# A change to a kernel

A Trainium2 kernel in raw Bass. Each change is traced through the code before it is run; then its result is given, and at the end why.

## The inputs

The reference program's inputs, by name, type and shape:

~~~text
x: float32 [4, 256, 128]
ctx_1024: float32 [4, 256, 128]
mask_1x1xSxS2_ik0: int32 [1, 1, 256, 256]
mask_BxS2_bk0: bool [4, 256]
L0_xattn_w_q: float32 [128, 128]
L0_xattn_b_q: float32 [128]
L0_xattn_w_k: float32 [128, 128]
L0_xattn_b_k: float32 [128]
L0_xattn_w_v: float32 [128, 128]
L0_xattn_b_v: float32 [128]
L0_xattn_w_o: float32 [128, 128]
L0_xattn_b_o: float32 [128]
L0_ffn_classifier_weight: float32 [40, 128]
L0_ffn_e_score_correction_bias: float32 [40]
L0_ffn_gate_up_proj: float32 [40, 128, 128]
L0_ffn_down_proj: float32 [32, 128, 64]
L1_xattn_Wq: float32 [128, 128]
L1_xattn_bq: float32 [128]
L1_xattn_Wk: float32 [128, 128]
L1_xattn_bk: float32 [128]
L1_xattn_Wo: float32 [128, 128]
L1_xattn_bo: float32 [128]
L1_ffn_scale: float32 [128]
L1_ffn_centroids: float32 [8, 128]
L1_ffn_up_w: float32 [8, 128, 512]
L1_ffn_down_w: float32 [8, 256, 128]
~~~

## The kernel

This version passes the check below. Parts that the changes do not touch are left out, as marked.

~~~python
import math
from contextlib import ExitStack
import numpy as np
import concourse.bass as bass
from concourse import mybir
F32 = mybir.dt.float32
F32R = mybir.dt.float32r
BF16 = mybir.dt.bfloat16
I32 = mybir.dt.int32
U8 = mybir.dt.uint8
ALU = mybir.AluOpType
ACT = mybir.ActivationFunctionType
AX = mybir.AxisListType
P = 128
B, S, D = 4, 256, 128
T = B * S
TILES = T // P
QT = S // P
H0, DK = 16, 8
PAIRS = H0 // 2
QUADS = H0 // 4
VW = DK + 1
E_ROUTED, E_ZERO, TOP_K, ROUTE_SCALE = 32, 8, 6, 2.5
E_ALL = E_ROUTED + E_ZERO
E1 = 8
UNITS = 16
CHUNK = UNITS * P
GROUPS, GT = 2, 512
MASKED = -float(2 ** 30)
W_PARTS = 3
# ... lines 31 to 39 stand in the diff
SM = {}
_at = 0
# ... lines 42 to 50 left out
def misc_uses():
# ... lines 52 to 54 left out
    for stage in (0, 1):
        for g in range(GROUPS):
            for u in range(UNITS):
                uses += [t for t in unit_tasks(stage, g, u) if t[0] in MISC_READER]
# ... lines 59 to 65 stand in the diff
}
PREP = {"norm0": 8, "kproj": 9, "xT": 9, "qproj": 10, "vproj": 12}
TAIL = {"ctx0": 0, "ctx1": 0, "ctxT": 1, "oproj": 2, "norm": 4, "xT2": 5, "logits": 6, "route": 7, "route1": 8,
# ... lines 69 to 71 left out
def slot_tasks(s):
    tasks = []
    if s == 0:
# ... lines 75 to 87 stand in the diff
def unit_tasks(stage, g, u):
    tasks = []
# ... lines 90 to 97 left out
def misc_index(task):
    return misc_uses().index(task)
def misc_reads(task):
    uses = misc_uses()
    k = uses.index(task)
    return sum(1 for t in uses[:k + 1] if MISC_READER[t[0]] == MISC_READER[task[0]])
def build(nc, x, ctx_t, ctx_tok, mask_q, mask_k, pad, small, rows, experts, ident, rope, sel, out):
    with ExitStack() as ctx:
        def sb(name, shape, dt=F32):
            return ctx.enter_context(nc.sbuf_tensor(name, shape, dt))
# ... lines 108 to 114 stand in the diff
        xres = sb("xres", [P, 2, QT, D])
        stats = sb("stats", [P, 2, QT, 6])
# ... lines 117 to 120 left out
        half = sb("half", [P, 2, QT])
        id32 = sb("id32", [P, P])
        id16 = sb("id16", [P, P], BF16)
# ... lines 124 to 126 left out
        maskb = sb("maskb", [P, 2, QT, S], BF16)
# ... lines 128 to 130 left out
        ones = sb("ones", [P, P])
        padneg = sb("padneg", [P, B, S], BF16)
        seln = sb("seln", [P, UNITS, P], BF16)
        ctxT = sb("ctxT", [P, T])
        ctxk = sb("ctxk", [P, TILES, D])
        xnT = sb("xnT", [P, 2, S])
        early = sb("early", [P, 6144])
        probs = early[:, 0:4096].rearrange("p (n r k q) -> p n r k q", n=4, r=2, k=QT)
        rot = early[:, 4096:6144].rearrange("p (n t i q) -> p n t i q", n=2, t=2, i=2)
        qk = sb("qk", [P, 2, S])
# ... lines 141 to 151 stand in the diff
        ctxn = sb("ctxn", [P, 2, QT, D])
        pad8 = ctxn[:, 0, :, :].rearrange("p t d -> p (t d)").bitcast(U8)
        ctxnT = sb("ctxnT", [P, 2, S])
        rt_neg = sb("rt_neg", [P, QT])
# ... lines 156 to 173 left out
        sg = early[:, 0:1024].rearrange("p (n t) -> p n t", n=2)
        h32 = early[:, 1024:2048].rearrange("p (n t) -> p n t", n=2)
# ... lines 176 to 185 left out
        c2 = sb("c2", [P, 3, E1])
# ... lines 187 to 189 left out
        d_mr = rt_mr[:, :, :].rearrange("p t e -> p (t e)")[:, 0:GT // P * 16].rearrange("p (t c) -> p t c", c=16)
        d_oh = rt_ws
# ... lines 192 to 203 stand in the diff
        consts_ready, masks_ready, norm_stats, normed = (sem(n) for n in ("consts_ready", "masks_ready", "norm_stats", "normed"))
        maxes_read = sem("maxes_read")
# ... lines 206 to 212 stand in the diff
            sem(n) for n in ("rstd_ready", "qks_ready", "pool_consts", "wsplit", "lo_ready", "acc4_ready"))
        exps_done, pv_evicted, act_exp_rt, silu_ready, hi_ready, y_evicted, whi_ready, xsq_done, qhi_ready = (
            sem(n) for n in ("exps_done", "pv_evicted", "act_exp_rt", "silu_ready", "hi_ready", "y_evicted",
                             "whi_ready", "xsq_done", "qhi_ready"))
        notfull_done, scores_max, scores_exp, pv_done, gates_done, wb_done, y_done = (
            sem(n) for n in ("notfull_done", "scores_max", "scores_exp", "pv_done", "gates_done", "wb_done", "y_done"))
# ... lines 219 to 226 left out
        def small_w(name):
# ... lines 228 to 239 stand in the diff
        LN_ORDER = [(0, 0), (0, 1)]
        for s in range(SLOTS):
            for name, b in slot_tasks(s):
# ... lines 243 to 253 left out
        def _(sp):
# ... lines 255 to 258 left out
            sp.dma_start(id32[:, :], ident).then_inc(in_ident, 16)
            sp.dma_start(sm[:, 0:SMALL_QK], small[:, 0:SMALL_QK]).then_inc(in_qkw, 16)
            sp.dma_start(ctxT[:, 0:S], ctx_t[:, 0:S]).then_inc(in_ctx0, 16)
            sp.dma_start(ropet[:, 2:4, :], rope[:, 2:4, :]).then_inc(in_ropek, 16)
            sp.dma_start(maskq_i[:, 0, :, :], mask_q).then_inc(in_mask, 16)
            sp.dma_start(maskq_i[:, 1, :, :], mask_k).then_inc(in_mask, 16)
            sp.dma_start(ropet[:, 0:2, :], rope[:, 0:2, :]).then_inc(in_rope, 16)
            x_batches(1, 2, in_x1)
            sp.dma_start(ctxT[:, S:T], ctx_t[:, S:T]).then_inc(in_ctx, 16)
            sp.dma_start(sm[:, SMALL_QK:SMALL], small[:, SMALL_QK:SMALL]).then_inc(in_small, 16)
            sp.dma_start(rowb[:, :], rows.to_broadcast([P, ROWS])).then_inc(in_rows, 16)
            def late_loads():
                x_batches(2, B, in_xrest)
                sp.dma_start(sg[:, :, :], sel[:, 0:1024]).then_inc(in_late, 16)
                sp.dma_start(h32[:, :, :], sel[:, 1024:2048]).then_inc(in_late, 16)
                sp.dma_start(pad8, pad.to_broadcast([P, T])).then_inc(in_pad, 16)
# ... lines 275 to 320 stand in the diff
                             acc[:, 4 * g:4 * g + 4, :]).then_inc(out_done, 16)
            sp.wait_ge(out_done, 16 * GROUPS)
        @block.gpsimd
        def _(pool):
            own = [0]
            def then(ins):
                own[0] += 1
                ins.then_inc(pool_self, 1)
                pool.wait_ge(pool_self, own[0])
            nc.gpsimd.memset(half[:, :, :], -0.5)
# ... lines 331 to 341 stand in the diff
                nc.gpsimd.tensor_tensor(rstd[:, at, :], veps[:, at, :], half[:, 0, :], ALU.pow).then_inc(rstd_ready, 1)
            def inv_sqrt_group(n):
                pool.wait_ge(norm_stats, n + 1)
                then(nc.gpsimd.tensor_scalar_add(veps[:, :, :], mv[:, :, :, 1], LN_EPS))
                nc.gpsimd.tensor_tensor(rstd[:, :, :], veps[:, :, :], half[:, :, :], ALU.pow).then_inc(rstd_ready, 1)
            def rms_factor(b):
                pool.wait_ge(norm_stats, ln_index(3, b) + 1)
                then(nc.gpsimd.tensor_scalar(rms[:, 0, :, :], mv[:, :, :, 1], 1.0 + RMS_EPS, LN_EPS * RMS_EPS, ALU.mult, ALU.add))
                nc.gpsimd.tensor_tensor(rms[:, 1, :, :], rms[:, 0, :, :], half[:, :, :], ALU.pow).then_inc(rms_ready, 1)
            def skip_shift(b):
                pool.wait_ge(rstd_ready, ln_index(3, b) + 1)
                then(nc.gpsimd.tensor_scalar(rms[:, 2, :, :], mv[:, :, :, 0], -1.0, None, ALU.mult))
                nc.gpsimd.tensor_tensor(rms[:, 2, :, :], rms[:, 2, :, :], rstd[:, :, :], ALU.mult).then_inc(shift_ready, 1)
            def split_qk(b, t):
                pool.wait_ge(qhi_ready, 2 * b + 2 - t)
                nc.gpsimd.tensor_tensor(qks[:, b % 2, t, 1, :], qk[:, t, :], qks[:, b % 2, t, 0, :].bitcast(F32),
                                        ALU.subtract).then_inc(qks_ready, 1)
# ... lines 359 to 368 left out
            def split_weights(i):
# ... lines 370 to 372 left out
                src = raw[:, (i // 2) % 2, 512 * (q % 2):512 * (q % 2 + 1)]
                nc.gpsimd.tensor_tensor(ws[:, 1, :], src, ws[:, 0, :].bitcast(F32), ALU.subtract).then_inc(wsplit, 1)
# ... lines 375 to 383 stand in the diff
                    if (name, b) == ("qproj", 0):
                        inv_sqrt(1, 1)
                    if name == "vproj" and 2 <= b + 1 < B:
# ... lines 387 to 395 left out
            for stage in (0, 1):
                for g in range(GROUPS):
                    for u in range(UNITS):
                        n = n_unit
                        for name, b in unit_tasks(stage, g, u):
# ... lines 401 to 411 left out
                            if name == "ohT":
                                pool.wait_ge(skip_normed, 2 * (b + 1))
                                nc.gpsimd.tensor_tensor(acc[:, 4 * b:4 * b + 4, :],
                                                        xres[:, :, :, :].rearrange("p a t d -> p (a t) d"),
                                                        xn[:, :, :, :].rearrange("p a t d -> p (a t) d"),
                                                        ALU.add).then_inc(acc4_ready, 1)
# ... lines 418 to 425 left out
                        n_unit += 1
        @block.scalar
        def _(act):
            def unpack_selectors():
                act.wait_ge(in_late, 48)
                nc.scalar.copy(seln[:, 0:8, :], sg[:, :, :].rearrange("p a (b n) -> p (a b) n", n=P))
                nc.scalar.copy(seln[:, 8:16, :], h32[:, :, :].rearrange("p a (b n) -> p (a b) n", n=P)).then_inc(act_self, 1)
                act.wait_ge(act_self, 1)
            def split_weights(i):
                c, q = i // 4, i % 4
                if q % 2 == 0:
# ... lines 437 to 442 left out
                if i == 12:
                    act.wait_ge(scores_exp, A_SLOTS)
# ... lines 445 to 447 left out
                src = raw[:, (i // 2) % 2, 512 * (q % 2):512 * (q % 2 + 1)]
                nc.scalar.copy(ws[:, 0, :], src).then_inc(whi_ready, 1)
            def evict(task, dst, src, bias=None):
                act.wait_ge(misc_full, misc_index(task) + 1)
                if bias is None:
                    nc.scalar.copy(dst, src).then_inc(misc_act, 1)
                else:
                    nc.scalar.activation(dst, src, ACT.Identity, bias=bias).then_inc(misc_act, 1)
            def misc_task(name, b):
                task = (name, b)
                m = misc_bank(task) if name in MISC_READER else None
                if name == "xT":
                    evict(task, xnT[:, b % 2, :], m[:, 0:S])
                elif name in ("qproj", "kproj"):
# ... lines 462 to 469 stand in the diff
                    act.wait_ge(misc_dve, misc_reads(task))
# ... lines 471 to 480 left out
                elif name in ("s1", "s1_"):
# ... lines 482 to 486 left out
                    last.then_inc(misc_act, 1)
# ... lines 488 to 498 left out
                elif name == "xT4":
                    act.wait_ge(misc_dve, misc_reads(task))
                    nc.scalar.copy(xs[:, 0, GT * b:GT * (b + 1)], cls32[:, :, :].rearrange("p a q -> p (a q)"))
# ... lines 502 to 525 stand in the diff
                if s == PAIRS:
# ... lines 527 to 529 left out
            def hidden_high(n):
# ... lines 531 to 533 left out
                nc.scalar.copy(hs(n)[:, 0, :], h32[:, n % 2, :]).then_inc(hi_ready, 1)
            wi = 12
            for n in range(4 * UNITS):
# ... lines 537 to 540 left out
                nc.scalar.activation(sg[:, n % 2, :], psum[:, n % 2, :], ACT.Silu).then_inc(silu_ready, 1)
# ... lines 542 to 559 left out
        def _(dve):
            own = [0]
            def then(ins):
                own[0] += 1
                ins.then_inc(dve_self, 1)
                dve.wait_ge(dve_self, own[0])
# ... lines 566 to 618 left out
            def misc_task(name, b):
# ... lines 620 to 625 left out
                if name in ("qproj", "kproj"):
# ... lines 627 to 629 left out
                    nc.vector.scalar_tensor_tensor(rot[:, b % 2, t, 1, :], m[:, S:2 * S], small_w(names[1]),
                                                   ropet[:, 2 * t + 1, :], ALU.add,
                                                   ALU.mult).then_inc(misc_dve, 1)
                    dve.wait_ge(misc_dve, misc_reads(task))
                    if b >= 1:
                        dve.wait_ge(qks_ready, 2 * b - t)
# ... lines 636 to 641 left out
                elif name == "vproj":
                    if b >= 3:
                        dve.wait_ge(pv_done, QUADS * (b - 2))
                    for k in range(QT):
                        last = nc.vector.tensor_tensor(
                            vheads[:, b % 3, k, :, 0:DK], m[:, D * k:D * (k + 1)].rearrange("p (h d) -> p h d", d=DK),
                            rowb[:, ROW_BV:ROW_BV + D].rearrange("p (h d) -> p h d", d=DK), ALU.add)
                    last.then_inc(misc_dve, 1)
# ... lines 650 to 657 stand in the diff
                    v = m.rearrange("p (h c) -> p h c", c=32)
                    then(nc.vector.reciprocal(rden[:, t, :], v[:, :, DK]))
                    nc.vector.tensor_tensor(ctxn[:, b % 2, t, :].rearrange("p (h d) -> p h d", d=DK), v[:, :, 0:DK],
                                            rden[:, t, :].unsqueeze(2).to_broadcast([P, H0, DK]),
                                            ALU.mult).then_inc(misc_dve, 1)
                elif name == "oproj":
                    then(nc.vector.tensor_tensor(x_in[:, 2 * b:2 * b + 2, :], x_in[:, 2 * b:2 * b + 2, :],
                                                 rowb[:, ROW_BO:ROW_BO + D].unsqueeze(1).to_broadcast([P, QT, D]), ALU.add))
                    nc.vector.tensor_tensor(xres[:, b % 2, :, :], x_in[:, 2 * b:2 * b + 2, :],
                                            m[:, 0:QT * D].rearrange("p (t d) -> p t d", t=QT), ALU.add).then_inc(misc_dve, 1)
                    dve.wait_ge(misc_dve, misc_reads(task))
# ... lines 669 to 761 left out
                elif name == "dist":
# ... lines 763 to 776 left out
                    last.then_inc(misc_dve, 1)
                elif name == "final":
                    nc.vector.tensor_tensor(acc[:, 4 * b:4 * b + 4, :], acc[:, 4 * b:4 * b + 4, :],
                                            m.rearrange("p (t d) -> p t d", t=4), ALU.add).then_inc(misc_dve, 1)
# ... lines 781 to 787 stand in the diff
                                dve.wait_ge(in_qkw, 16)
                                dve.wait_ge(in_ropek, 16)
                            if task == ("qproj", 0):
# ... lines 791 to 796 left out
                            if task == ("xT", 1):
                                norm_end(1, x_in[:, QT:2 * QT, :])
# ... lines 799 to 812 stand in the diff
                            norm_end(ln_index(0, b), x_in[:, QT * b:QT * (b + 1), :])
# ... lines 814 to 822 stand in the diff
                nc.vector.tensor_tensor(sg[:, n % 2, :], sg[:, n % 2, :], psum[:, 2 + n % 2, :],
                                        ALU.mult).then_inc(up_read, 1)
# ... lines 825 to 828 left out
                nc.vector.tensor_tensor(h32[:, n % 2, :], sg[:, n % 2, :], psum[:, 4, :],
                                        ALU.mult).then_inc(hidden_ready, 1)
                for name, b in unit_tasks(stage, g, u):
                    misc_task(name, b)
                if n >= LOW_ON_DVE:
                    dve.wait_ge(hi_ready, n + 1)
                    nc.vector.tensor_tensor(hs(n)[:, 1, :], h32[:, n % 2, :], hs(n)[:, 0, :].bitcast(F32),
                                            ALU.subtract).then_inc(last_lo_ready, 1)
            misc_task("final", GROUPS - 1)
        @block.tensor
        def _(pe):
# ... lines 840 to 846 left out
            def mm(o, w, r, start=True, stop=True):
                return nc.tensor.matmul(o, w, r, start=start, stop=stop, skip_group_check=True)
# ... lines 849 to 852 left out
            def misc_task(name, b):
# ... lines 854 to 866 left out
                elif name == "qproj":
                    pe.wait_ge(misc_act, misc_reads(("xT", b)))
# ... lines 869 to 875 left out
                elif name == "vproj":
                    pe.wait_ge(in_small, 16)
                    for k in range(QT):
# ... lines 879 to 889 stand in the diff
                    pe.wait_ge(misc_dve, misc_reads(("ctx1", b)))
                    for t in range(QT):
                        last = nc.tensor.transpose(m[:, P * t:P * (t + 1)], ctxn[:, b % 2, t, :], id32[:, :])
                elif name == "oproj":
                    pe.wait_ge(misc_act, misc_reads(("ctxT", b)))
# ... lines 895 to 901 left out
                elif name == "logits":
                    pe.wait_ge(misc_dve, misc_reads(("xT2", b)))
# ... lines 904 to 957 left out
                elif name == "ohT":
                    pe.wait_ge(misc_dve, misc_reads(("dist", b)))
                    for t in range(4):
                        last = nc.tensor.transpose(m[0:W_PARTS * E_ROUTED, P * t:P * (t + 1)], d_oh[:, t // 2, t % 2, :], id32[:, :])
                last.then_inc(misc_full, 1)
            for task in slot_tasks(0):
                misc_task(*task)
                if task == ("qproj", 0):
                    pe.wait_ge(masks_ready, 1)
                    pe.wait_ge(pool_consts, 1)
                    for t in range(QT):
                        last = mm(psum[:, BANK_NOTFULL, P * t:P * (t + 1)], ones[:, :], iddiag[:, t, :])
                    last.then_inc(notfull_done, 1)
# ... lines 971 to 1033 stand in the diff
                pe.wait_ge(hi_ready, n + 1)
                if n < LOW_ON_DVE:
                    pe.wait_ge(lo_ready, n + 1)
                else:
                    pe.wait_ge(last_lo_ready, n - LOW_ON_DVE + 1)
                if n == 2 * UNITS + UNITS // 2:
                    pe.wait_ge(wsplit, 24)
# ... lines 1041 to 1047 stand in the diff
            for n in range(4 * UNITS):
                stage, g, u = n // (2 * UNITS), (n // UNITS) % 2, n % UNITS
                w = ws0 if stage == 0 else ws1
                toks = slice(GT * g, GT * (g + 1))
                if u == 0:
                    if stage == 0:
                        pe.wait_ge(misc_dve, misc_reads(("xT2", 2 * g + 1)))
# ... lines 1055 to 1061 stand in the diff
                        pe.wait_ge(wsplit, 22)
                cols = slice(P * u, P * (u + 1))
# ... lines 1064 to 1066 left out
                split3(psum[:, 2 + n % 2, :], w[:, 1, 0, cols], w[:, 1, 1, cols], xs[:, 0, toks], xs[:, 1, toks],
                       True, True).then_inc(gates_done, 1)
                if n >= DOWN_LAG:
# ... lines 1070 to 1077 stand in the diff
                    mm(psum[:, 4, :], seln[:, u, :], wT[:, toks]).then_inc(wb_done, 1)
                for task in unit_tasks(stage, g, u):
                    misc_task(*task)
# ... lines 1081 to 1083 left out
def rope_tables():
    inv = (1.0 / 10000.0 ** (np.arange(0, DK, 2, dtype=np.float32) / DK)).astype(np.float32)
    f = np.arange(S, dtype=np.float32)[None, :] * np.concatenate([inv, inv])[:, None]
# ... lines 1087 to 1093 stand in the diff
        for e in range(2):
            for i in range(W_PARTS):
                m[E_ROUTED * i + 2 * u + e, u, 64 * e:64 * (e + 1)] = 1.0
    return m.reshape(P, UNITS * P)
def kernel(x, ctx_1024, mask_1x1xSxS2_ik0, mask_BxS2_bk0, L0_xattn_w_q, L0_xattn_b_q, L0_xattn_w_k, L0_xattn_b_k,
# ... lines 1099 to 1101 left out
           L1_ffn_down_w):
    import concourse.bacc as bacc
# ... lines 1104 to 1110 stand in the diff
    small = np.concatenate([
        bq[plain][:, None], bq[turned][:, None], bk[plain][:, None], bk[turned][:, None], wq[plain].T, wq[turned].T,
# ... lines 1113 to 1124 left out
        a(L1_ffn_down_w).reshape(UNITS, P, D).transpose(1, 0, 2).reshape(P, CHUNK)], axis=1)
# ... lines 1126 to 1138 left out
~~~

## The check

Each version is built for the chip and then run in the instruction-level simulator with its race detector on. The run must end, and the outputs must be finite and agree with the reference within bounds. A version can fail by a data race, a semaphore race, a deadlock, NaN or inf, wrong values, a read of memory that it has not written, or a refusal by the build. The simulator fills memory that was never written with NaN and refuses most reads of bytes that still belong to an earlier tile.

## Change 1, to the kernel above

~~~diff
--- before.py
+++ after.py
@@ -31,9 +31,10 @@
 NEG = -3.0e38
 TAKEN = 3.0e38
 LN_EPS, RMS_EPS = 1e-5, 1e-6
-LAG = 3
+HEADS = 2 * B * PAIRS
+A_RING = 3
 A_SLOTS = B * PAIRS
-B_START = PAIRS + LAG
+B_START = 7
 SLOTS = A_SLOTS + B_START + 1
 DOWN_LAG = 3
 LOW_ON_DVE = 4 * UNITS - 1
@@ -59,7 +60,7 @@
     uses += [("final", GROUPS - 1)]
     return uses
 MISC_READER = {
-    "xT": "act", "qproj": "dve", "kproj": "dve", "vproj": "dve", "maxT": "dve", "ctx0": "dve",
+    "xT": "act", "qproj": "dve", "kproj": "dve", "vproj": "dve", "maxT": "act", "csum": "dve", "ctx0": "dve",
     "ctx1": "dve", "ctxT": "act", "oproj": "dve", "xT2": "dve", "logits": "dve", "wT": "dve", "yT": "dve",
     "k1proj": "act", "xT3": "act", "q1": "act", "s1": "act", "s1_": "act", "pT": "act", "pT_": "act", "pv1": "act",
     "oproj1": "dve", "xT4": "dve", "dist": "dve", "ohT": "dve", "final": "dve",
@@ -75,13 +76,15 @@
         return [("kproj", 0), ("xT", 0), ("qproj", 0), ("kproj", 1), ("xT", 1), ("qproj", 1), ("vproj", 0)]
     if s == PAIRS - 1:
         tasks.append(("vproj", 1))
+    if s == PAIRS + 2:
+        tasks.append(("csum", 0))
     for b in range(B):
         for name, at in PREP.items():
             if b > 1 and s == PAIRS * (b - 2) + at:
                 tasks.append((name, b))
-        if s == PAIRS * (b + 1) - 1:
-            tasks.insert(0, ("maxT", b))
         tasks += tail_tasks(s, b)
+    if s % (PAIRS // 2) == 0 and s // (PAIRS // 2) <= 2 * B:
+        tasks.append(("maxT", s // (PAIRS // 2) - 1))
     return tasks
 def tail_tasks(s, b):
     return [(name, b) for name, at in TAIL.items() if s == PAIRS * b + B_START + PAIRS + 1 + at]
@@ -108,7 +111,7 @@
         def sem(name):
             return ctx.enter_context(nc.semaphore(name))
         psum = ctx.enter_context(nc.psum_tensor("psum", [P, 8, 512], F32))
-        qk_scratch = nc.dram_tensor("qk_scratch", [B, 2, 2, 2, DK * PAIRS, S], F32, kind="Internal").ap()
+        qk_scratch = nc.dram_tensor("qk_scratch", [B, 2, 2, P, S], F32, kind="Internal").ap()
         x_in = sb("x_in", [P, TILES, D])
         acc = x_in
         xn = sb("xn", [P, 2, QT, D])
@@ -141,11 +144,11 @@
         parts = sb("parts", [P, 2048], F32R)
         qks = parts[:, :].rearrange("p (n t l q) -> p n t l q", n=2, t=2, l=2)
         big = sb("big", [P, 6 * CHUNK], F32R)
-        stacks = big[:, :].rearrange("p (t b j q) -> p t b j q", t=2, b=3, j=PAIRS)
+        stacks = big[:, 0:2 * B * QUADS * S].rearrange("p (t b j q) -> p t b j q", t=2, b=B, j=QUADS)
         vaug = sb("vaug", [P, 3, QT, VW * H0 + 32 - VW])
         vheads = vaug[:, :, :, 0:VW * H0].rearrange("p b k (h c) -> p b k h c", c=VW)
-        rowmax = sb("rowmax", [P, 2, QT, 16])
-        maxrow = sb("maxrow", [16, 2, S], F32R)
+        negmax = sb("negmax", [P, 2, QT, QUADS, 4])
+        maxrow = sb("maxrow", [4, 2, 2 * S], F32R)
         pvT = sb("pvT", [P, QUADS, S])
         maskq_i = pvT[:, :, :].bitcast(I32).rearrange("p (m t) k -> p m t k", m=2)
         rden = sb("rden", [P, 2, H0])
@@ -192,12 +195,11 @@
         in_x, in_x1, in_xrest, in_ctx0, in_ctx, in_qkw, in_small, in_ident, in_rope, in_ropek, in_mask, in_rows, in_pad, in_late = (
             sem(n) for n in ("in_x", "in_x1", "in_xrest", "in_ctx0", "in_ctx", "in_qkw", "in_small", "in_ident", "in_rope", "in_ropek",
                              "in_mask", "in_rows", "in_pad", "in_late"))
-        ones_rows = sem("ones_rows")
         in_raw = [sem(f"in_raw{i}") for i in range(12)]
         scratch_k = [sem(f"scratch_k{b}") for b in range(B)]
         scratch_q = [sem(f"scratch_q{b}") for b in range(B)]
         stack_in = [sem(f"stack_in{b}") for b in range(B)]
-        maxrow_in = [sem(f"maxrow_in{b}") for b in range(B)]
+        maxrow_in = [sem(f"maxrow_in{b}_{i}") for b in range(B) for i in range(2)]
         out_done = sem("out_done")
         dve_self, pool_self, act_self = sem("dve_self"), sem("pool_self"), sem("act_self")
         misc_full, misc_dve, misc_act = sem("misc_full"), sem("misc_dve"), sem("misc_act")
@@ -206,7 +208,7 @@
         hidden_ready, up_read, nm1_ready, dve_consts, qk_ready, xlo_ready, routed, x4_ready = (
             sem(n) for n in ("hidden_ready", "up_read", "nm1_ready", "dve_consts", "qk_ready", "xlo_ready",
                              "routed", "x4_ready"))
-        last_lo_ready, csum_done = sem("last_lo_ready"), sem("csum_done")
+        last_lo_ready = sem("last_lo_ready")
         rw_ready, skip_normed, rms_ready, shift_ready = (
             sem(n) for n in ("rw_ready", "skip_normed", "rms_ready", "shift_ready"))
         rstd_ready, qks_ready, pool_consts, wsplit, lo_ready, acc4_ready = (
@@ -228,12 +230,15 @@
             return sm[:, SM[name][0]:SM[name][1]]
         def misc_bank(task):
             return psum[:, 6 + misc_index(task) % 2, :]
-        BANK_PV = 4
+        BANK_PV = 5
         BANK_NOTFULL = 5
-        def b_bank(t):
-            return 0 if t + B_START >= A_SLOTS and t % 2 == 1 else 2
-        def a_bank(s):
-            return 2 if s < B_START and s % 2 == 1 else 0
+        def a_bank(s, r):
+            return (2 * s + r) % A_RING
+        def b_bank(t, r):
+            return r if t + B_START >= A_SLOTS and (t + B_START - A_SLOTS) % 2 == 1 else A_RING + r
+        def head_rows(i, r, n):
+            g = 2 * (i % 2) + r
+            return slice(32 * g, 32 * g + n)
         def ln_index(kind, b):
             return LN_ORDER.index((kind, b))
         block = ctx.enter_context(nc.Block())
@@ -275,46 +280,43 @@
                 sp.dma_start(ctxk[:, :, :], ctx_tok.rearrange("(t p) d -> p t d", p=P)).then_inc(in_late, 16)
             def stack_batch(b):
                 def write(t, written):
-                    for r in range(2):
-                        sp.dma_start(qk_scratch[b, r, t].rearrange("l c q -> c l q"),
-                                     qks[64 * r:64 * (r + 1), b % 2, t, :, :].bitcast(F32)).then_inc(written, 16)
-                def rows_of(t, r, first):
-                    return stacks[64 * r + first:64 * r + first + 16, t, b % 3, :, :].bitcast(F32).rearrange("c j q -> c (j q)")
-                def read_both(t, r, first):
-                    src = qk_scratch[b, r, t].rearrange("l (d j) q -> (l d) (j q)", j=PAIRS)
-                    sp.dma_start(rows_of(t, r, first), src).then_inc(stack_in[b], 16)
-                def read_turned(r):
-                    src = qk_scratch[b, r, 0].rearrange("l (d j) q -> l d (j q)", j=PAIRS)
-                    for half in range(2):
-                        sp.dma_start(rows_of(0, r, 16)[8 * half:8 * (half + 1), :], src[1 - half]).then_inc(stack_in[b], 16)
+                    sp.dma_start(qk_scratch[b, t].rearrange("l p q -> p l q"), qks[:, b % 2, t, :, :].bitcast(F32)).then_inc(written, 16)
+                def rows_of(t, g, first, n):
+                    return stacks[32 * g + first:32 * g + first + n, t, b, :, :].bitcast(F32).rearrange("c j q -> c (j q)")
+                def read_both(t, g):
+                    src = qk_scratch[b, t].rearrange("l (g d j) q -> g d l (j q)", g=4, d=DK)[g]
+                    sp.dma_start(rows_of(t, g, 0, 2 * DK), src).then_inc(stack_in[b], 16)
+                def read_twice(t, g):
+                    src = qk_scratch[b, t, 0].rearrange("(g d j) q -> g d (j q)", g=4, d=DK)[g]
+                    sp.dma_start(rows_of(t, g, 0, 2 * DK), src.unsqueeze(1).to_broadcast([DK, 2, QUADS * S])).then_inc(stack_in[b], 16)
+                def read_one(t, g, l):
+                    src = qk_scratch[b, t, l].rearrange("(g d j) q -> g d (j q)", g=4, d=DK)[g]
+                    sp.dma_start(rows_of(t, g, 2 * DK, DK), src).then_inc(stack_in[b], 16)
                 sp.wait_ge(qks_ready, 2 * b + 1)
                 write(1, scratch_k[b])
-                sp.wait_ge(scratch_k[b], 32)
-                if b >= 3:
-                    sp.wait_ge(scores_exp, PAIRS * (b - 2))
-                read_both(1, 0, 0)
+                sp.wait_ge(scratch_k[b], 16)
+                for g in range(4):
+                    read_both(1, g)
                 sp.wait_ge(qks_ready, 2 * b + 2)
                 write(0, scratch_q[b])
-                read_both(1, 0, 16)
-                read_both(1, 1, 0)
-                read_both(1, 1, 16)
-                sp.wait_ge(scratch_q[b], 32)
-                for r in range(2):
-                    read_both(0, r, 0)
-                    read_turned(r)
-            def maxrow_batch(b):
-                sp.wait_ge(misc_dve, misc_reads(("maxT", b)))
-                for r in range(2):
-                    sp.dma_start(stacks[64 * r + 32:64 * r + 33, 0, b % 3, :, :].bitcast(F32),
-                                 maxrow[PAIRS * r:PAIRS * (r + 1), b % 2, :].bitcast(F32)).then_inc(maxrow_in[b], 16)
+                for g in range(4):
+                    read_one(1, g, 0)
+                sp.wait_ge(scratch_q[b], 16)
+                for g in range(4):
+                    read_twice(0, g)
+                    read_one(0, g, 1)
+            def ones_beside_keys(b):
+                for g in range(4):
+                    sp.dma_start(stacks[32 * g + 24:32 * g + 25, 1, b, :, :].bitcast(F32), ones[0:8, :]).then_inc(stack_in[b], 16)
             for s in range(SLOTS):
                 for name, b in slot_tasks(s):
                     if name == "kproj":
+                        if b == 0:
+                            sp.wait_ge(pool_consts, 1)
+                        ones_beside_keys(b)
                         stack_batch(b)
                         if b == 1:
                             late_loads()
-                    if name == "maxT":
-                        maxrow_batch(b)
             for g in range(GROUPS):
                 sp.wait_ge(misc_dve, misc_reads(("final", g)))
                 sp.dma_start(out[GT * g:GT * (g + 1), :].rearrange("(t p) d -> p t d", p=P),
@@ -331,11 +333,6 @@
             nc.gpsimd.memset(ones[:, :], 1.0)
             nc.gpsimd.memset(wT[:, :], 0.0).then_inc(pool_consts, 1)
             pool.wait_ge(pool_consts, 1)
-            def ones_beside_keys(buffer):
-                for r in range(2):
-                    nc.gpsimd.memset(stacks[64 * r + 32:64 * r + 33, 1, buffer, :, :].bitcast(F32), 1.0).then_inc(ones_rows, 1)
-                pool.wait_ge(ones_rows, 2 * (buffer + 1))
-            ones_beside_keys(0)
             def inv_sqrt(n, at):
                 pool.wait_ge(norm_stats, n + 1)
                 then(nc.gpsimd.tensor_scalar_add(veps[:, at, :], mv[:, at, :, 1], LN_EPS))
@@ -375,9 +372,6 @@
             inv_sqrt(0, 0)
             wi = 0
             for s in range(SLOTS):
-                if s in (1, 2):
-                    pool.wait_ge(qks_ready, 4)
-                    ones_beside_keys(s)
                 for name, b in slot_tasks(s):
                     if name in ("qproj", "kproj"):
                         split_qk(b, int(name == "kproj"))
@@ -462,8 +456,15 @@
                     t = int(name == "kproj")
                     act.wait_ge(qk_ready, 2 * b + 2 - t)
                     if b >= 2:
-                        act.wait_ge((scratch_k if t else scratch_q)[b - 2], 32)
+                        act.wait_ge((scratch_k if t else scratch_q)[b - 2], 16)
                     nc.scalar.copy(qks[:, b % 2, t, 0, :], qk[:, t, :]).then_inc(qhi_ready, 1)
+                elif name == "maxT":
+                    if b >= 2:
+                        act.wait_ge(maxrow_in[b - 2], 16)
+                    evict(task, maxrow[:, b % 2, :], m[0:4, :])
+                    act.wait_ge(misc_act, misc_reads(task))
+                    nc.scalar.dma_start(stacks[24:128:32, 0, b // 2, 2 * (b % 2):2 * (b % 2) + 2, :].bitcast(F32).rearrange("g j q -> g (j q)"),
+                                        maxrow[:, b % 2, :].bitcast(F32)).then_inc(maxrow_in[b], 16)
                 elif name == "ctxT":
                     evict(task, ctxnT[:, b % 2, :], m[:, 0:S])
                 elif name == "logits":
@@ -502,24 +503,29 @@
                     nc.scalar.activation(xsq[:, :, :], cls32[:, :, :], ACT.Square).then_inc(xsq_done, 1)
             for s in range(SLOTS):
                 t = s - B_START
+                tasks = sorted(slot_tasks(s), key=lambda task: (s == 0 and task[1], task[0] != "xT"))
+                for name, b in tasks:
+                    if s == 0 or MISC_READER.get(name) == "act":
+                        misc_task(name, b)
+                if t >= 2 and t % 2 == 0:
+                    c = t // 2 - 1
+                    act.wait_ge(pv_done, c + 1)
+                    if c == 0:
+                        act.wait_ge(masks_ready, 1)
+                    elif c % QUADS == 0:
+                        act.wait_ge(misc_full, misc_index(("ctx1", c // QUADS - 1)) + 1)
+                    nc.scalar.copy(pvT[:, c % QUADS, :], psum[:, BANK_PV, 0:S]).then_inc(pv_evicted, 1)
                 if 0 <= t < A_SLOTS:
                     act.wait_ge(scores_exp, t + 1)
                     if t >= 4:
                         act.wait_ge(pv_done, (t - 4) // 2 + 1)
+                    bank = b_bank(t, 0)
                     nc.scalar.activation(probs[:, t % 4, :, :, :],
-                                         psum[:, b_bank(t):b_bank(t) + 2, :].rearrange("p r (k q) -> p r k q", k=QT),
+                                         psum[:, bank:bank + 2, :].rearrange("p r (k q) -> p r k q", k=QT),
                                          ACT.Exp).then_inc(exps_done, 1)
-                if t >= 4 and t % 4 == 0:
-                    c = t // 4 - 1
-                    act.wait_ge(pv_done, 2 * (c + 1))
-                    if c == 0:
-                        act.wait_ge(masks_ready, 1)
-                    elif c % 2 == 0:
-                        act.wait_ge(misc_full, misc_index(("ctx1", c // 2 - 1)) + 1)
-                    nc.scalar.copy(pvT[:, 2 * (c % 2):2 * (c % 2) + 2, :],
-                                   psum[:, BANK_PV + c % 2, :].rearrange("p (a q) -> p a q", a=2)).then_inc(pv_evicted, 1)
-                for name, b in sorted(slot_tasks(s), key=lambda task: (s == 0 and task[1], task[0] != "xT")):
-                    misc_task(name, b)
+                for name, b in tasks:
+                    if s > 0 and MISC_READER.get(name) != "act":
+                        misc_task(name, b)
                 if s == 2:
                     for k in range(2):
                         nc.scalar.dma_start(raw[:, k, :], experts[:, 0, 1024 * k:1024 * (k + 1)]).then_inc(in_raw[k], 16)
@@ -650,8 +656,8 @@
                     if 2 <= b + 1 < B:
                         dve.wait_ge(in_xrest, 16)
                         norm_begin((b + 1) % 2, x_in[:, QT * (b + 1):QT * (b + 2), :])
-                elif name == "maxT":
-                    nc.vector.tensor_scalar(maxrow[:, b % 2, :], m[0:16, 0:S], -1.0, None, ALU.mult).then_inc(misc_dve, 1)
+                elif name == "csum":
+                    nc.vector.tensor_copy(c2[:, 1, :], m[:, 0:E1]).then_inc(misc_dve, 1)
                     dve.wait_ge(misc_dve, misc_reads(task))
                 elif name in ("ctx0", "ctx1"):
                     t = 0 if name == "ctx0" else 1
@@ -781,7 +787,6 @@
                     dve.wait_ge(misc_dve, misc_reads(task))
             for s in range(SLOTS):
                 if s < A_SLOTS:
-                    b, j = s // PAIRS, s % PAIRS
                     if s == 0:
                         for task in slot_tasks(0):
                             if task == ("kproj", 0):
@@ -799,14 +804,6 @@
                             if task == ("vproj", 0):
                                 dve.wait_ge(in_rows, 16)
                             misc_task(*task)
-                    dve.wait_ge(scores_max, s + 1)
-                    bank = a_bank(s)
-                    for r in range(2):
-                        for t in range(QT):
-                            last = nc.vector.tensor_tensor_reduce(
-                                psum[:, bank + r, S * t:S * (t + 1)], psum[:, bank + r, S * t:S * (t + 1)], maskb[:, 0, t, :], 1.0, NEG, ALU.add,
-                                ALU.max, rowmax[:, b % 2, t, PAIRS * r + j:PAIRS * r + j + 1])
-                    last.then_inc(maxes_read, 1)
                 if s > 0:
                     for name, b in slot_tasks(s):
                         if name == "norm0":
@@ -814,9 +811,13 @@
                         misc_task(name, b)
                 if s == PAIRS:
                     late_consts()
-                if s == PAIRS + 2:
-                    dve.wait_ge(csum_done, 1)
-                    then(nc.vector.tensor_copy(c2[:, 1, :], psum[:, BANK_NOTFULL, 0:E1]))
+                if s < A_SLOTS:
+                    b, i = s // PAIRS, s % PAIRS
+                    dve.wait_ge(scores_max, s + 1)
+                    for r in range(2):
+                        nc.vector.tensor_reduce(negmax[:, b % 2, :, i // 2, 2 * (i % 2) + r],
+                                                psum[:, a_bank(s, r), :].rearrange("p (t k) -> p t k", t=QT), AX.X,
+                                                ALU.max, negate=True).then_inc(maxes_read, 1)
             for n in range(4 * UNITS):
                 stage, g, u = n // (2 * UNITS), (n // UNITS) % 2, n % UNITS
                 dve.wait_ge(silu_ready, n + 1)
@@ -879,11 +880,16 @@
                         last = mm(m[:, D * k:D * (k + 1)], ctxT[:, S * b + P * k:S * b + P * (k + 1)], small_w("wv"))
                 elif name == "maxT":
                     pe.wait_ge(maxes_read, PAIRS * (b + 1))
-                    for t in range(QT):
-                        last = nc.tensor.transpose(m[0:16, P * t:P * (t + 1)], rowmax[:, b % 2, t, :], id32[:, :])
+                    for j in range(2):
+                        for t in range(QT):
+                            last = nc.tensor.transpose(m[0:4, S * j + P * t:S * j + P * (t + 1)],
+                                                       negmax[:, b // 2 % 2, t, 2 * (b % 2) + j, :], id32[:, :])
+                elif name == "csum":
+                    pe.wait_ge(consts_ready, 1)
+                    last = mm(m[:, 0:E1], ones[:, :], c2[:, 1, :])
                 elif name in ("ctx0", "ctx1"):
                     t = 0 if name == "ctx0" else 1
-                    pe.wait_ge(pv_evicted, 2 * (b + 1))
+                    pe.wait_ge(pv_evicted, QUADS * (b + 1))
                     for q in range(QUADS):
                         last = nc.tensor.transpose(m[:, P * q:P * (q + 1)], pvT[:, q, P * t:P * (t + 1)], id32[:, :])
                 elif name == "ctxT":
@@ -971,63 +977,66 @@
             for s in range(SLOTS):
                 t = s - B_START
                 has_a, has_b = s < A_SLOTS, 0 <= t < A_SLOTS
-                a_b, a_j, b_b, b_j = s // PAIRS, s % PAIRS, t // PAIRS, t % PAIRS
+                a_b, a_i, b_b, b_i = s // PAIRS, s % PAIRS, t // PAIRS, t % PAIRS
+                tasks = slot_tasks(s) if s > 0 else []
+                def mask_a(r):
+                    if 2 * s + r >= A_RING:
+                        pe.wait_ge(maxes_read, 2 * s + r - A_RING + 1)
+                    mm(psum[:, a_bank(s, r), :], id16[:, :], maskb[:, 0, :, :].rearrange("p t k -> p (t k)"), True, False)
+                def scores_a(q, r):
+                    return mm(psum[:, a_bank(s, r), S * q:S * (q + 1)], stacks[head_rows(a_i, r, 24), 0, a_b, a_i // 2, P * q:P * (q + 1)],
+                              stacks[head_rows(a_i, r, 24), 1, a_b, a_i // 2, :], False, q == QT - 1)
+                def scores_b(k, r):
+                    return mm(psum[:, b_bank(t, r), S * k:S * (k + 1)], stacks[head_rows(b_i, r, 25), 1, b_b, b_i // 2, P * k:P * (k + 1)],
+                              stacks[head_rows(b_i, r, 25), 0, b_b, b_i // 2, :], False, k == QT - 1)
                 if has_a:
-                    reads = s if s >= 1 and a_bank(s) == a_bank(s - 1) else s - 1
-                    if reads >= 1:
-                        pe.wait_ge(maxes_read, reads)
-                    bank = a_bank(s)
-                    if a_j == 0:
-                        pe.wait_ge(stack_in[a_b], 160)
-                        if a_b < 3:
-                            pe.wait_ge(ones_rows, 2 * (a_b + 1))
-                    for q in range(QT):
-                        for r in range(2):
-                            rows_r = slice(64 * r, 64 * r + 32)
-                            last = mm(psum[:, bank + r, S * q:S * (q + 1)], stacks[rows_r, 0, a_b % 3, a_j, P * q:P * (q + 1)],
-                                      stacks[rows_r, 1, a_b % 3, a_j, :])
-                    last.then_inc(scores_max, 1)
-                if has_b:
-                    if t == 0:
-                        pe.wait_ge(maxes_read, B_START)
-                    if s == A_SLOTS:
-                        pe.wait_ge(maxes_read, A_SLOTS)
-                    bank = b_bank(t)
-                    reads = t if t >= 1 and b_bank(t - 1) == bank else t - 1
-                    if reads >= 1:
-                        pe.wait_ge(exps_done, reads)
-                    for r in range(2):
-                        mm(psum[:, bank + r, :], id16[:, :], maskb[:, 1, :, :].rearrange("p k q -> p (k q)"), True, False)
-                    if b_j == 0:
-                        pe.wait_ge(maxrow_in[b_b], 32)
-                    for k in range(QT):
-                        for r in range(2):
-                            rows_r = slice(64 * r, 64 * r + 33)
-                            last = mm(psum[:, bank + r, S * k:S * (k + 1)], stacks[rows_r, 1, b_b % 3, b_j, P * k:P * (k + 1)],
-                                      stacks[rows_r, 0, b_b % 3, b_j, :], False, k == QT - 1)
-                    last.then_inc(scores_exp, 1)
-                if t >= 1 and t % 2 == 0:
+                    mask_a(0)
+                for task in tasks:
+                    if task[0] != "maxT":
+                        misc_task(*task)
+                if has_a:
+                    mask_a(1)
+                for task in tasks:
+                    if task[0] == "maxT":
+                        misc_task(*task)
+                if t >= 2 and t % 2 == 0:
                     quad = t // 2 - 1
                     pb = quad // QUADS
                     pe.wait_ge(exps_done, 2 * quad + 2)
                     if quad % QUADS == 0:
                         pe.wait_ge(misc_dve, misc_reads(("vproj", pb)))
-                    if quad % 2 == 0 and quad >= 4:
-                        pe.wait_ge(pv_evicted, quad // 2 - 1)
+                    if quad >= 1:
+                        pe.wait_ge(pv_evicted, quad)
                     for k in range(QT):
                         for g in range(4):
-                            p, r = 2 * quad + g // 2, g % 2
                             h = 4 * (quad % QUADS) + g
-                            last = mm(psum[32 * g:32 * (g + 1), BANK_PV + (quad // 2) % 2, S * (quad % 2):S * (quad % 2 + 1)],
-                                      vaug[:, pb % 3, k, VW * h:VW * h + 32], probs[:, p % 4, r, k, :],
+                            last = mm(psum[32 * g:32 * (g + 1), BANK_PV, 0:S],
+                                      vaug[:, pb % 3, k, VW * h:VW * h + 32], probs[:, (2 * quad + g // 2) % 4, g % 2, k, :],
                                       k == 0, k == QT - 1)
                     last.then_inc(pv_done, 1)
-                if s > 0:
-                    for task in slot_tasks(s):
-                        misc_task(*task)
-                if s == PAIRS + 2:
-                    pe.wait_ge(consts_ready, 1)
-                    mm(psum[:, BANK_NOTFULL, 0:E1], ones[:, :], c2[:, 1, :]).then_inc(csum_done, 1)
+                if has_b:
+                    if s == A_SLOTS + 1:
+                        pe.wait_ge(maxes_read, HEADS)
+                    reads = t if t >= 1 and b_bank(t - 1, 0) == b_bank(t, 0) else t - 1
+                    if reads >= 1:
+                        pe.wait_ge(exps_done, reads)
+                    for r in range(2):
+                        mm(psum[:, b_bank(t, r), :], id16[:, :], maskb[:, 1, :, :].rearrange("p k q -> p (k q)"), True, False)
+                    if b_i % 4 == 0:
+                        pe.wait_ge(maxrow_in[2 * b_b + b_i // 4], 16)
+                if has_a and a_i == 0:
+                    pe.wait_ge(stack_in[a_b], 320)
+                for half in range(QT):
+                    if has_a:
+                        for r in range(2):
+                            last_a = scores_a(half, r)
+                    if has_b:
+                        for r in range(2):
+                            last_b = scores_b(half, r)
+                if has_a:
+                    last_a.then_inc(scores_max, 1)
+                if has_b:
+                    last_b.then_inc(scores_exp, 1)
             def down(n):
                 stage, g, u = n // (2 * UNITS), (n // UNITS) % 2, n % UNITS
                 w = ws0 if stage == 0 else ws1
@@ -1041,7 +1050,7 @@
                 if u == 0 and n > 0:
                     pe.wait_ge(y_evicted, n // UNITS)
                 if n == 0:
-                    pe.wait_ge(pv_evicted, 2 * B)
+                    pe.wait_ge(pv_evicted, QUADS * B)
                 cols = slice(P * u, P * (u + 1))
                 split3(psum[:, 5, :], w[:, 2, 0, cols], w[:, 2, 1, cols], hs(n)[:, 0, :], hs(n)[:, 1, :],
                        u == 0, u == UNITS - 1).then_inc(y_done, 1)
@@ -1055,7 +1064,7 @@
                         pe.wait_ge(wsplit, 12)
                         pe.wait_ge(act_self, 1)
                         if g == 0:
-                            pe.wait_ge(maxes_read, A_SLOTS)
+                            pe.wait_ge(maxes_read, HEADS)
                             pe.wait_ge(exps_done, A_SLOTS)
                     else:
                         pe.wait_ge(xlo_ready, g + 1)
@@ -1070,8 +1079,6 @@
                     down(n - DOWN_LAG)
                 if u == 0:
                     pe.wait_ge(misc_dve, misc_reads(("wT", 2 * g + 1) if stage == 0 else ("ohT", g)))
-                    if n == 0:
-                        pe.wait_ge(pv_evicted, 2 * B - 1)
                 if stage == 0 or u % 2 == 0:
                     if n >= 1:
                         pe.wait_ge(hidden_ready, n)
@@ -1087,7 +1094,7 @@
     cos, sin = np.cos(f), np.sin(f)
     sign = np.array([-1.0] * (DK // 2) + [1.0] * (DK // 2), np.float32)[:, None]
     one = np.stack([cos / math.sqrt(DK), sign * sin / math.sqrt(DK), cos, sign * sin], axis=1)
-    return np.tile(np.repeat(one, PAIRS, axis=0), (2, 1, 1)).astype(np.float32)
+    return np.tile(np.repeat(one, QUADS, axis=0), (4, 1, 1)).astype(np.float32)
 def selectors():
     m = np.zeros((P, UNITS, P), np.float32)
     for u in range(UNITS):
@@ -1104,7 +1111,7 @@
     from concourse.bass_utils import run_bass_kernel_spmd as run
     a = np.asarray
     swap = np.concatenate([np.arange(1, DK, 2), np.arange(0, DK, 2)])
-    heads = DK * np.arange(H0).reshape(PAIRS, 2).T
+    heads = DK * np.arange(H0).reshape(QUADS, 4).T
     plain = (heads[:, None, :] + np.arange(DK)[None, :, None]).reshape(-1)
     turned = (heads[:, None, :] + swap[None, :, None]).reshape(-1)
     wq, wk, bq, bk = a(L0_xattn_w_q), a(L0_xattn_w_k), a(L0_xattn_b_q), a(L0_xattn_b_k)
~~~

### Trace

1. Hunks in order.
- Constants: LAG goes, `HEADS = 64`, `A_RING = 3`, `B_START` 11 to 7, SLOTS 44 to 40.
- `MISC_READER`: maxT moves to "act"; csum joins on "dve".
- `slot_tasks`: csum at s=10, maxT once per half batch, last in its slot.
- qk_scratch, stacks (now indexed by b, four row groups), negmax, maxrow `[4, 2, 512]`.
- Semaphores: ones_rows and csum_done go; maxrow_in becomes 8 semaphores.
- Banks: A in 0-2, B in 3-4 (0-1 on alternate late slots), PV in 5.
- SP: new scratch DMAs, and ones by DMA. Pool: its ones memsets go.
- ACT: act-read tasks, PV eviction, exp, then the other tasks.
- DVE: one negated reduce per head, after the slot's tasks.
- PE: masks added by matmul, new slot order, changed counts.
- Rope and head tables: grouping by quads.

2. Counts on the stacks. Per batch: ones 4, keys 4 + 4, queries 4 + 4, so 20 DMAs. 20 x 16 = 320, which is what `pe.wait_ge(stack_in[a_b], 320)` asks for. Each scratch write is now one DMA, so 16 is its full count. Rows 2d and 2d+1 hold key high/low against query high/high; rows 16-23 hold key high against query low; row 24 holds ones against the negated maximum. The A scores use 24 rows and the B scores 25. Group starts 0, 32, 64, 96 are legal row positions. Stacks take 2 x 4 x 4 x 256 = 8192 of big's 12288 columns. These counts agree.

3. A ring. Does `mask_a` overwrite an unread bank? Head h = 2s+r replaces head h-3 and waits for maxes_read >= h-2. At s=1, r=1: head 3 waits for 1, and head 0 has been read. At s=31, r=1: head 63 waits for 61. One increment per head gives 64 = HEADS. At s=33 the B scores use banks 0-1 after waiting for HEADS. The waits cover every reuse.

4. maxT. Slot 4 runs maxT 0, with maxes_read >= 8 from slots 0-3. Slot 32 runs maxT 7, with 64. Four 128-column transposes fill m[0:4, 0:512], one bank. Rows go to partitions 24, 56, 88, 120 through dim 0 of the DMA. B's first use is s=7 and waits on maxrow_in[0]; the second half is used at s=11 after maxT 1 at s=8. ACT waits for its own eviction before issuing the DMA. PE puts maxT last, matching its place in the list. The ordering holds here.

5. What else lives in the memory that B writes four slots earlier? `probs = early[:, 0:4096]...`, with probs[:, 0] = early[0:1024] and probs[:, 1] = early[1024:2048]. `sg = early[:, 0:1024]` and `h32 = early[:, 1024:2048]` occupy the same bytes. SP's `late_loads` fills both from sel, with `then_inc(in_late, 16)`. Those selectors must reach seln through `unpack_selectors`, which starts with `act.wait_ge(in_late, 48)`.

6. Where can ACT run that unpack? The call is not printed, so its place has to be bounded.
- Before the slot loop it could not finish: late_loads follows `stack_batch(1)`, whose `sp.wait_ge(qks_ready, 3)` needs ACT's qhi copies from slot 0.
- In the loop the printed pieces are the act tasks, the PV eviction, the exp, the other tasks, and `if s == 2` with only raw loads. None of these calls it, and the printed xT, qproj, kproj and maxT branches do not wait on in_late.
- The remaining place before the old first exp at s=11 is the block under `if s == PAIRS:`, at the end of slot 8, whose body is left out. Later would have been after probs overwrote sg in the passing version.

7. Run the new order. At s=7, t=0: ACT waits `scores_exp` >= 1 and writes probs[:, 0], all 1024 columns of sg. At s=8, t=1 it writes the h32 half, and only then reaches `if s == PAIRS:`. Does any wait order the sel DMA before the s=7 exp? scores_exp 1 comes from PE, which has waited for stack_in[0], maxrow_in[0], masks and maxes_read. stack_in[0] belongs to DMAs issued before late_loads. Sharing SP's queue gives no help: the Trainium skill's DMA page says completion is not FIFO per issuing engine and that only the completion semaphore orders. in_late is a separate semaphore, and no printed wait on it precedes s=7. So the selector DMA and the ACT exp both write early[0:1024] with nothing between them. Even with the DMA landed, unpack would then read probabilities.

8. Shifted tail tasks: does the new B_START make slots collide? ctxT b runs at 8b + 7 + 8 + 1 + 1 = 8b + 17, formerly 8b + 21. xT 3 runs at 8 + 9 = 17. Slot 17 is now ctxT 0, kproj 3, xT 3, at indices i, i+1, i+2, so ctxT 0 and xT 3 share a misc bank. ACT sorts with `task[0] != "xT"`, taking xT 3 first and waiting for misc_full >= i+3. PE must not refill that bank before ctxT 0 is evicted; its guard is in omitted lines. With a guard on misc_act, PE waits for ctxT while ACT waits for xT, a cycle. Without one, the bank is overwritten unread. Also, oproj 0's wait on the ctxT count would be met by xT's increment. This is a second fault, ten slots later.

9. PV. Quad 0 runs at t=2, and each quad waits for pv_evicted >= quad, so the single bank 5 is drained before reuse. Slot 9's eviction precedes the exp on ACT, and PE needs only exps_done 2, given by slots 7 and 8. ctx0 of batch 0 at s=16 waits for pv_evicted 4, reached at s=15. No cycle arises here. The sharing of bank 5 with the notfull result depends partly on omitted DVE lines.

10. The reduce takes one PSUM input and writes SBUF, legal for VectorE. The csum copy reads a misc bank under misc_full. Neither is a concern.

11. Ranking. The overlap in early comes at slot 7: exp of t=0 against the in-flight selector load, unordered on every schedule. The slot 17 collision would stop the run, or corrupt a misc bank, but is reached later. The unseen body under `if s == PAIRS:` is the main uncertainty; the printed lines leave no earlier place for the in_late wait. The forecast is a data race on the bytes of sg, with a hang at slot 17 as the second possibility.

Verdict before the run: it fails with a data race (chance of passing: 4 in 100).

### Result

The version failed with a data race.

~~~text
RaceCondition: Single-core race (core 0)
WRITE(early) without proper synchronization with prior op WRITE(early) that updates in_late to 16, but this WRITE only waited on in_late >= 0. The prior op is SDMA packets on HWDGE queue of SP (qSPDynamicHW) engines 0,1,2,3,4,5,6,7,8,9,10,11,12,13,14,15 (#57 on engine 0).
Prior Instruction I-118 :  SP DMACopy out=[dt.float32@early_set:[[6144, 128], [1, 1024]]] in=[dt.float32@sel_set:[[2048, 128], [1, 1024]]] queue=qSPDynamicHW mode=Copy oob_is_err=True cce_op=AluOpType.bypass single_packet=False ant_dge_precooked=True  update:S[in_late]+=16
Current Instruction I-538 : ACT Activation wait:S[scores_exp]>=1 out=[dt.float32@early_set:[[6144, 128], [1, 1024]]] in=[dt.float32@psum_set+1536:[[4096, 128], [1, 1024]], 0, 1, 0] func=ActivationFunctionType.Exp  update:S[exps_done]++1
~~~

## Trying a fix

Step 7 found the race: I-118, the selector load into the 1,024 columns of `sg`, counts on `in_late`, while I-538, the first Exp, waits only for `scores_exp`>=1. `B_START = 7` is the trigger. Step 8's slot 17 order is mended too; both keep the earlier start.

~~~diff
--- before.py
+++ after.py
@@ -504,5 +504,5 @@
             for s in range(SLOTS):
                 t = s - B_START
-                tasks = sorted(slot_tasks(s), key=lambda task: (s == 0 and task[1], task[0] != "xT"))
+                tasks = sorted(slot_tasks(s), key=lambda task: s == 0 and (task[1], task[0] != "xT"))
                 for name, b in tasks:
                     if s == 0 or MISC_READER.get(name) == "act":
@@ -530,5 +530,5 @@
                     for k in range(2):
                         nc.scalar.dma_start(raw[:, k, :], experts[:, 0, 1024 * k:1024 * (k + 1)]).then_inc(in_raw[k], 16)
-                if s == PAIRS:
+                if s == B_START - 1:
                     unpack_selectors()
                 if s % 3 == 2 and 1 <= s // 3 <= 12:
~~~

The unpack likely stands under the moved condition, so ACT waits for `in_late` 48 and reads `sg` and `h32` at the end of slot 6, before the first Exp. The loads depend only on slot 0 work, so no cycle is expected. With list order kept after slot 0, `ctxT` 0 is evicted before `xT` 3. The unseen body and the shifted tail slots remain the main risks. Chance of passing: 66 in 100.

The patched version passed the check.

The try calls the body under the moved condition unseen, but the unchanged line below it in the patch prints it: `unpack_selectors()`. So the `in_late` wait now precedes the first Exp, and the pass agrees with that. The patch cures the race, and was not run on a chip. It gives up slack: ACT needs the selectors two slots sooner. Loading them outside `early` in `late_loads` is another place. No run tested the sort hunk alone.

## Why change 1 failed

Bytes that a DMA fills may be written again only once its data is known to have landed, as a wait for its completion semaphore in full shows, and its last reader is done; the Trainium skill's DMA page gives the first half. Before the change, the first Exp came in slot 11, behind the unpack in slot 8. A chip would be exposed too: even an early load would be lost, since the Exps of slots 7 and 8 overwrite both selector halves before the unpack.

The trace in hindsight. The forecast was right, and step 7 decided it. Step 6 placed the unpack under `if s == PAIRS:` by elimination, since the kernel's print leaves the body out; the patch prints `unpack_selectors()` under that condition, which bears the placing out. Step 8's second fault was never run and rests on left-out bank guards and on part of `misc_uses`. Its slots recount: ctxT 0 at 7 + 8 + 1 + 1 = 17, xT 3 at 8 + 9 = 17. The patched version does not have it: after slot 0 the sort key is False for each task, so ACT keeps the order of `slot_tasks(s)` among the tasks it evicts.

To carry over. When a change moves a pipeline stage to an earlier slot, list every buffer aliased with what that stage writes, and check that the alias's load and its last reader are still ordered before the new first write.
